# A change to a kernel

A Trainium2 kernel in raw Bass for eight cores. Each change is traced through the code before it is run; then its result is given, and at the end why.

## The inputs

From the reference program:

~~~python
kernel_name = 'mk_xattn_ffn_d2_seqx_r4_f62a4c'
~~~

The reference program's inputs, by name, type and shape, before any split over the cores:

~~~text
x: float32 [8, 256, 256]
ctx_1024: float32 [8, 256, 256]
mask_BxSxS2_bf0: bool [8, 256, 256]
L0_xattn_Wq: float32 [256, 256]
L0_xattn_bq: float32 [256]
L0_xattn_Wk: float32 [256, 256]
L0_xattn_bk: float32 [256]
L0_xattn_Wv: float32 [256, 256]
L0_xattn_bv: float32 [256]
L0_xattn_Wo: float32 [256, 256]
L0_xattn_bo: float32 [256]
L0_xattn_rel_k_table: float32 [33, 16]
L0_xattn_rel_v_table: float32 [33, 16]
L0_ffn_W_router: float32 [256, 4]
L0_ffn_W1: float32 [4, 256, 1024]
L0_ffn_b1: float32 [4, 1024]
L0_ffn_Wo: float32 [1024, 256]
L0_ffn_bo: float32 [256]
L0_ffn_ln_gamma: float32 [256]
L0_ffn_ln_beta: float32 [256]
L1_xattn_Wq: float32 [256, 256]
L1_xattn_Wk: float32 [256, 256]
L1_xattn_Wv: float32 [256, 256]
L1_xattn_Wout: float32 [256, 256]
L1_xattn_b_out: float32 [256]
L1_ffn_weight: float32 [256, 256]
~~~

## The kernel

This version passes the check below. Parts that the changes do not touch are left out, as marked.

~~~python
from contextlib import ExitStack
import numpy as np
import concourse.bass as bass
from concourse import mybir
F32 = mybir.dt.float32
BF16 = mybir.dt.bfloat16
U8 = mybir.dt.uint8
ALU = mybir.AluOpType
ACT = mybir.ActivationFunctionType
AX = mybir.AxisListType
NCORES = 8
P = 128
S, D = 256, 256
H = 16
DK = D // H
H8 = H // 2
T = S // P
C = D // P
E, I = 4, 1024
IC = I // P
R = 16
PARTS = 3
MASKED = 1.0e30
LN_EPS = 1e-5
FFN_EPS = 1e-12
BIT_EPS = 1e-8
ROUND = 1.5 * 2.0 ** 23
ROWS = 32
RG = P // ROWS
G = H // RG
STEPS = ROWS - DK
BAND = 2 * R - 1
JB = 3 * R
WIN = ROWS + JB - 1
MARGIN = R - 1
KPAD = MARGIN + S + 2 * R + 1
SCR = P * (WIN + 1)
PASSES = 4
PAIRS = H // 2
N_PAIRS = PASSES * PAIRS
S_RING, W_RING, WT_RING = 3, 3, 6
TILE = (1, 0)
KEYS = (S, S, S, P)
WARM_UP = 9
SETUP_PACKS = {
# ... lines 46 to 50 left out
CONTEXT_PACKS = {
# ... lines 52 to 54 left out
LATE_PACK = dict(wo0=C * D, wq1=C * D, wo1=C * D, wb=C * D, wr=C * E)
CONSTS = dict(ident=P, mask_q=S, step_k=S, step_v=T * STEPS, tail_mask=JB - BAND, parity=2, firsts=E)
def offsets(pack, at=0):
    out = {}
    for name, n in pack.items():
        out[name] = (at, n)
        at += n
    return out, at
def heads_of(n):
    layer, hp = n // (2 * PAIRS), n % PAIRS
    if layer == 0:
        g = 2 * (hp // RG)
        return (RG * g + hp % RG, RG * (g + 1) + hp % RG)
    return (2 * hp, 2 * hp + 1)
def wt_slot(n):
    return n + n // RG
ON_SCALAR = (0, 3, 4, 9, 10, 12, 15, 16, 17, 18, 21, 22, 23, 24, 25, 28, 29, 30, 31)
SLOTS_ON_SCALAR = {wt_slot(n) for n in ON_SCALAR}
def copies(slot):
    by_scalar = sum(i in SLOTS_ON_SCALAR for i in range(slot + 1))
    return slot + 1 - by_scalar, by_scalar
ORDER_TABLE = """
# ... lines 77 to 114 left out
ORDER = [(step, int(n)) for step, n in (entry.split() for entry in ORDER_TABLE.replace("\n", ",").split(",") if entry.strip())]
NORM_KIND = {"ffn_stats": 1, "ffn_out": 2, "l1_stats": 3, "x3_stats": 4}
NORM_ORDER = [0, 1] + [T * NORM_KIND[step] + t for step, t in ORDER if step in NORM_KIND]
def norm_count(n):
    return NORM_ORDER.index(n) + 1
def _program(nc, x, mask, consts, packs, late, rows_in, b1, w1_in, wf_in, out):
    with ExitStack() as stack:
        def sb(name, shape, dt=F32):
            return stack.enter_context(nc.sbuf_tensor(name, shape, dt))
        def sem(name):
            return stack.enter_context(nc.semaphore(name))
        def dram(name, shape):
            return nc.dram_tensor(name, shape, F32, kind="Internal").ap()
        const_mem = sb("const_mem", [P, sum(CONSTS.values())])
        const_at, _ = offsets(CONSTS)
        def const(name):
            at, n = const_at[name]
            return const_mem[:, at:at + n]
# ... lines 133 to 146 left out
        def setup(name):
            return setup_at[name]
        def chunks(ap, c=C):
            return ap.rearrange("p (c d) -> p c d", c=c)
# ... lines 151 to 154 left out
        def late_w(name):
            at, n = late_at[name]
            return late_mem[:, at:at + n].rearrange("p (c d) -> p c d", c=C)
# ... lines 158 to 178 left out
        band_T = [m.rearrange("p (m q) -> p m q", m=6) for m in (start_mem[:, 0:6 * P], rel1_flat[:, late_at1:late_at1 + 6 * P])]
        fn_T = [chunks(m) for m in (start_mem[:, 6 * P:8 * P], rel1_flat[:, late_at1 + 6 * P:late_at1 + 8 * P])]
        gelu_T = w0_flat[:, 1024:1024 + IC * P].rearrange("p (i s) -> p i s", i=IC)
        q1 = w0_flat[:, 2048:2048 + T * 2 * C * P].rearrange("p (t a o s) -> p t a o s", t=T, a=2, o=C)
        n2_T = chunks(w0_flat[:, 4096:4096 + C * P])
        oh_T = w0_flat[:, 4096 + C * P:4096 + (C + 1) * P].bitcast(BF16).rearrange("p (t s) -> p t s", t=T)
        k0 = sb("k0", [P, RG, G, S])
        k1 = sb("k1", [P, RG, C, S])
        v0 = sb("v0", [P, T, H, ROWS])
        v1 = sb("v1", [P, T, H, ROWS])
        q_plain, XT = chunks(start_mem[:, 0:C * S]), chunks(start_mem[:, C * S:])
        q0 = sb("q0", [P, G, S])
        band = sb("band", [P, T, C, JB, H8])
        sm = sb("sm", [P, S_RING, 2, S])
        wt = sb("wt", [P, WT_RING, T, 2, P])
        wt_flat = wt[:, :, :, :, :].rearrange("p n k i q -> p (n k i q)")
        step_bk = chunks(wt_flat[:, 0:2 * S], 2)
        mx = sb("mx", [P, PASSES, H])
        sums = sb("sums", [P, PASSES, H])
# ... lines 198 to 202 left out
        mask_add = sb("mask_add", [P, T, S])
        def tokens(name):
            return sb(name, [P, T, D])
        X, XN, X1, FN, Y, X2, N2 = [tokens(n) for n in ("X", "XN", "X1", "FN", "Y", "X2", "N2")]
        XB, XG, FB, XB2, X3 = X, X1, FN, X2, Y
        o_ext = [o_ext0[:, :, :], Y[:, :, :].rearrange("p t (g q) -> p (t g) q", q=P)]
        k1_plain = N2
        NORMS = 5 * T
        st6, mv, rs = sb("st6", [P, NORMS, 6]), sb("mv", [P, NORMS, 2]), sb("rs", [P, NORMS])
        oh, lg, lmax = sb("oh", [P, P]), sb("lg", [P, E]), sb("lmax", [P, 2])
        am = sb("am", [P, T, 3])
        a_q, a_qT = start_mem[:, 0:D // 2].bitcast(BF16), chunks(start_mem[:, D // 2:D].bitcast(BF16))
        wsum, wscale = sb("wsum", [P, 2]), sb("wscale", [P, 1])
        ones, minus_half = sb("ones", [P, 1]), sb("minus_half", [P, 1])
        gate = sb("gate", [P, N_PAIRS + NORMS])
        PS = stack.enter_context(nc.psum_tensor("PS", [P, 8, 512], F32))
        PT, PO, SIDE_A, SIDE_B = 3, 5, 6, 7
        XT_BANK, Q_BANK, K0_BANK = (3, 7), ((4, 2), (3, 1)), (0, 4)
        K1_BANK, V1_BANK = 2, 0
        OUT = (SIDE_A, SIDE_B)
        CHAIN_A, CHAIN_B = (SIDE_A, 0), (SIDE_B, 1)
        DOWN, N2T, Q1 = ((2, 0), (SIDE_A, 0)), ((PT, 0), (SIDE_A, C * P)), ((PT + 1, 0), (SIDE_B, 0))
        def bank(n):
            return PS[:, n, :]
        def wait_copied(engine, slot):
            for signal, count in zip(wt_sbuf, copies(slot)):
                if count:
                    engine.wait_ge(signal, count)
        def copy_of(n):
            nk = KEYS[n // PAIRS] // P
            return wt[:, n % WT_RING, 0:nk, :, :], bank(PT + wt_slot(n) % 2).rearrange("p (i k q) -> p k i q", i=2, k=T)[:, 0:nk, :, :]
        def part(at, n):
            return PS[:, at[0], at[1]:at[1] + n]
        e_scr = [dram(f"e_scr{t}", (SCR * H,)) for t in range(T)]
        w_scr = [dram(f"w_scr{t}", (SCR * H,)) for t in range(T)]
        def skewed(scr, first=0, last=JB):
            return bass.AP(scr.tensor, first * H8, [[(WIN + 1) * H8, P], [SCR * H8, C], [1, (last - first) * H8]])
        def window(scr, g, first=0, halves=C):
            return bass.AP(scr.tensor, (first * SCR + ROWS * g * WIN + ROWS * g) * H8, [[WIN * H8, ROWS], [SCR * H8, halves], [1, WIN * H8]])
        x_loaded = [sem(f"x_loaded{u}") for u in range(T)]
# ... lines 243 to 245 left out
        b1_loaded, mask_loaded, w1_loaded, wf_loaded = sem("b1_loaded"), sem("mask_loaded"), sem("w1_loaded"), sem("wf_loaded")
        scr_zeroed, stored = sem("scr_zeroed"), sem("stored")
        band_written = [sem(f"band_written{t}") for t in range(T)]
        rel_loaded = [sem(f"rel_loaded{t}") for t in range(T)]
        w_written = [sem(f"w_written{t}") for t in range(T)]
        band_loaded = [sem(f"band_loaded{t}") for t in range(T)]
        k0_zeroed, k1_zeroed, w0_zeroed, v1_zeroed = [sem(f"k0_zeroed{half}") for half in range(2)], sem("k1_zeroed"), sem("w0_zeroed"), sem("v1_zeroed")
        k1_spread = sem("k1_spread")
        var_ready, rs_ready = sem("var_ready"), sem("rs_ready")
        ones_made = sem("ones_made")
        zeros_made, pool_consts, pool_order, dve_order = sem("zeros_made"), sem("pool_consts"), sem("pool_order"), sem("dve_order")
        xn_ready, xT_psum, xT_sbuf = sem("xn_ready"), sem("xT_psum"), sem("xT_sbuf")
        q1_sbuf = sem("q1_sbuf")
        q_psum, q_sbuf, qr_psum, band_copied, tail_made = sem("q_psum"), sem("q_sbuf"), sem("qr_psum"), sem("band_copied"), sem("tail_made")
        bd_ready, mx_ready, qx_psum, q0_ready = sem("bd_ready"), sem("mx_ready"), sem("qx_psum"), sem("q0_ready")
        k0_ready = [sem(f"k0_ready{half}") for half in range(2)]
        k0_psum, v0_psum, v0_ready = sem("k0_psum"), sem("v0_psum"), sem("v0_ready")
        k1_psum, k1_ready, v1_psum, v1_ready = sem("k1_psum"), sem("k1_ready"), sem("v1_psum"), sem("v1_ready")
        wscale_ready = sem("wscale_ready")
        abs_made, wb_ready, xb_ready, mask_ready = sem("abs_made"), sem("wb_ready"), sem("xb_ready"), sem("mask_ready")
        scores_psum, scored, exped, wt_psum, weighed = [sem(n) for n in ("scores_psum", "scored", "exped", "wt_psum", "weighed")]
# ... lines 267 to 276 left out
        block = stack.enter_context(nc.Block())
        def of_tile(u):
            return slice(TILE[u] * P, (TILE[u] + 1) * P)
        def tile(ap, u):
            return ap[of_tile(u), :]
        @block.sync
        def _(sp):
            def load_pack(n):
                sp.dma_start(pack_at[n], packs[n]).then_inc(pack_loaded[n], 16)
            for u in range(T):
                sp.dma_start(X[:, u, :], tile(x, u)).then_inc(x_loaded[u], 16)
            sp.dma_start(const_mem[:, :], consts).then_inc(const_loaded, 16)
            for n in ("q", "k", "c", "x"):
                load_pack(n)
            sp.dma_start(b1_sb[:, :], b1.rearrange("e (c i) -> (e c) i", i=E * I // P)).then_inc(b1_loaded, 16)
            sp.wait_ge(k0_zeroed[0], 1)
            for u in range(T):
                sp.dma_start(skewed(e_scr[u], JB, WIN + 1), k0[:, 0, 0:2, :]).then_inc(scr_zeroed, 16)
            def windows(u, origin):
                for g in range(RG):
                    k = TILE[u] * P + ROWS * g - origin
                    yield g, slice(ROWS * g, ROWS * (g + 1)), slice(k, k + WIN)
            for u in range(T):
                sp.wait_ge(band_copied, u + 1)
                sp.wait_ge(tail_made, u + 1)
                sp.dma_start(skewed(e_scr[u]), band[:, u, :, :, :].rearrange("p o j h -> p o (j h)")).then_inc(band_written[u], 16)
                sp.wait_ge(zeros_made, u + 1)
                sp.wait_ge(scr_zeroed, 16 * T)
                sp.wait_ge(band_written[u], 16)
                for g, queries, keys in windows(u, 0):
                    sp.dma_start(rel[u][queries, :, keys, :].rearrange("p o k h -> p o (k h)"), window(e_scr[u], g)).then_inc(rel_loaded[u], 16)
            load_pack("v")
            load_pack("r")
            sp.dma_start(late_mem[:, :], late).then_inc(late_loaded, 16)
            for u in range(T):
                sp.dma_start(mask_u8[:, u, :], tile(mask, u)).then_inc(mask_loaded, 16)
            sp.wait_ge(b1_zeroed, 1)
            for i in range(PARTS):
                sp.wait_ge(b1_split, 2 * i + 1)
                sp.dma_start(b1_parts[ROWS * i:ROWS * i + E, :], b1_cut[:, i, :]).then_inc(b1_ready, 16)
            for step, u in ORDER:
                if step == "unload" and u < 2 * T:
                    t, half = u // 2, u % 2
                    sp.wait_ge(exped, RG * (u + 1))
                    for g, queries, keys in windows(t, MARGIN - key0[t]):
                        sp.dma_start(window(w_scr[t], g, half, 1), probs0[t][queries, half:half + 1, keys, :].rearrange("p o k h -> p o (k h)")).then_inc(w_written[t], 16)
                    sp.wait_ge(w_written[t], 16 * RG * (half + 1))
                    sp.dma_start(band[:, t, half, :, :].rearrange("p j h -> p (j h)"),
                                 bass.AP(w_scr[t].tensor, half * SCR * H8, [[(WIN + 1) * H8, P], [1, JB * H8]])).then_inc(band_loaded[t], 16)
                    if u == 2 * T - 1:
                        sp.wait_ge(k1_ready, 1)
                        sp.wait_ge(k1_zeroed, 1)
                        for r in range(RG):
                            own = slice(ROWS * r, ROWS * (r + 1))
                            sp.dma_start(k1[own, r, :, :], k1_plain[own, :, :]).then_inc(k1_spread, 16)
                elif step == "finish":
                    sp.wait_ge(out_ready, u + 1)
                    sp.dma_start(tile(out, u), N2[:, u, :]).then_inc(stored, 16)
            sp.wait_ge(stored, 16 * T)
        @block.gpsimd
        def _(pool):
            Gp = nc.gpsimd
            def deviation(n):
                pool.wait_ge(var_ready, norm_count(n))
                Gp.tensor_tensor(rs[:, n:n + 1], rs[:, n:n + 1], minus_half[:, :], ALU.pow).then_inc(rs_ready, 1)
            Gp.memset(ones[:, :], 1.0).then_inc(ones_made, 1)
            Gp.memset(minus_half[:, :], -0.5).then_inc(ones_made, 1)
            Gp.memset(k0[:, 2:RG, :, :], 0.0).then_inc(k0_zeroed[1], 1)
            Gp.memset(w0[:, :, S:, :], 0.0).then_inc(w0_zeroed, 1)
            pool.wait_ge(ones_made, 2)
            for u in range(T):
                deviation(u)
            Gp.memset(rel0[:, :, :, :], 0.0).then_inc(zeros_made, 1)
            Gp.memset(rel1[:, :, :, :], 0.0).then_inc(zeros_made, 1)
            Gp.memset(v1[:, :, :, :], 0.0).then_inc(v1_zeroed, 1)
            Gp.memset(k1[:, :, :, :], 0.0).then_inc(k1_zeroed, 1)
            pool.wait_ge(const_loaded, 16)
            Gp.tensor_copy(v0[:, :, :, DK:ROWS], step_v.unsqueeze(2).broadcast_to([P, T, H, STEPS])).then_inc(pool_consts, 1)
            Gp.tensor_copy(ident_bf[:, :], ident).then_inc(pool_consts, 1)
            Gp.memset(b1_parts[:, :], 0.0).then_inc(b1_zeroed, 1)
            Gp.memset(oh[:, :], 0.0).then_inc(oh_zeroed, 1)
            pool.wait_ge(b1_loaded, 16)
            for i in range(PARTS):
                Gp.tensor_copy(b1_cut[:, i, :], b1_sb[:, :]).then_inc(b1_split, 1)
                if i + 1 < PARTS:
                    pool.wait_ge(b1_split, 2 * i + 1)
                    Gp.tensor_tensor(b1_sb[:, :], b1_sb[:, :], b1_cut[:, i, :], ALU.subtract).then_inc(b1_split, 1)
                    pool.wait_ge(b1_split, 2 * i + 2)
            pool.wait_ge(pack_loaded["r"], 16)
            Gp.tensor_tensor(dv[:, :, :].rearrange("p a b -> p (a b)"), setup("dv_plus"), setup("dv_minus"), ALU.subtract).then_inc(pool_consts, 1)
            Gp.tensor_tensor(mxv[:, :, :].rearrange("p a b -> p (a b)"), setup("mxv_plus"), setup("mxv_minus"), ALU.subtract).then_inc(pool_consts, 1)
            pool.wait_ge(pool_consts, 4)
            pool.wait_ge(v0_ready, 1)
            pool.wait_ge(k0_ready[1], 2 * RG)
            def load_expert(e):
                pool.dma_start(w1[:, e, :, :], w1_in[e].rearrange("(c p) i -> p c i", p=P)).then_inc(w1_loaded, 16)
            load_expert(0)
            pool.wait_ge(w_written[0], 16 * RG * C)
            pool.dma_start(rows[:, :, :].rearrange("p r d -> p (r d)"), rows_in.partition_broadcast(P)).then_inc(rows_loaded, 16)
            for e in range(1, E):
                load_expert(e)
            pool.wait_ge(rows_loaded, 16)
            pool.wait_ge(xn_ready, T)
            Gp.tensor_tensor(XB[:, :, :], X[:, :, :], rows[:, BO0:BO0 + 1, :].broadcast_to([P, T, D]), ALU.add).then_inc(xb_ready, 1)
            pool.wait_ge(mask_loaded, 16 * T)
            Gp.tensor_scalar(mask_add[:, :, :], mask_u8[:, :, :], MASKED, None, ALU.mult).then_inc(pool_order, 1)
            pool.wait_ge(pool_order, 1)
            for u in range(T):
                Gp.affine_select(out=mask_add[:, u, :], in_=mask_add[:, u, :], compare_op=ALU.is_ge, fill=MASKED,
                                 base=TILE[u] * P, pattern=[[-1, S]], channel_multiplier=1).then_inc(mask_ready, 1)
            def add_row(dst, src, row, t):
                return Gp.tensor_tensor(dst[:, t, :], src[:, t, :], rows[:, row, :], ALU.add)
            for step, t in ORDER:
# ... lines 390 to 399 left out
                elif step == "l1_in":
                    pool.wait_ge(n2_ready, t + 1)
                    add_row(XB2, X2, BO1, t).then_inc(xb2_ready, 1)
        @block.scalar
        def _(act):
            A = nc.scalar
            def copy(dst, src):
                return A.activation(dst, src, ACT.Copy)
            for u in range(T):
                act.wait_ge(xT_psum, u + 1)
                copy(XT[:, :, of_tile(u)], chunks(bank(XT_BANK[u])[:, 0:C * P])).then_inc(xT_sbuf, 1)
            act.wait_ge(pack_loaded["q"], 16)
            for u in range(T):
                act.wait_ge(q_psum, C * u + 1)
                A.activation(q_plain[:, 0, of_tile(u)], bank(Q_BANK[u][0])[:, 0:P], ACT.Identity, bias=setup("bq")[:, 0:1]).then_inc(q_sbuf, 1)
            for t in range(T):
                act.wait_ge(qr_psum, t + 1)
                copy(band[:, t, :, 0:BAND, :], bank(5 + t).rearrange("p (o r h) -> p o r h", o=C, h=H8)[:, :, 0:BAND, :]).then_inc(band_copied, 1)
            for half in range(2):
                act.wait_ge(k0_zeroed[half], 1)
            act.wait_ge(pack_loaded["k"], 16)
            act.wait_ge(k0_psum, 2)
            for r in range(RG):
                own = slice(ROWS * r, ROWS * (r + 1))
                for g in range(2, G):
                    A.activation(k0[own, r, g, :], chunks(bank(K0_BANK[1]))[own, g - 2, :], ACT.Identity, bias=setup("bk")[own, g:g + 1]).then_inc(k0_ready[1], 1)
            for step, n in ORDER:
                if step == "scores":
                    a = n // PAIRS
                    act.wait_ge(scored, n + 1)
                    if n == 0:
                        act.wait_ge(w0_zeroed, 1)
                    if n - W_RING >= T * PAIRS:
                        act.wait_ge(wt_psum, wt_slot(n - W_RING) + 1)
                    for i, h in enumerate(heads_of(n)):
                        nk = KEYS[a]
# ... lines 436 to 439 left out
                elif step == "probs_T" and n in ON_SCALAR:
                    act.wait_ge(wt_psum, wt_slot(n) + 1)
                    if n >= WT_RING:
                        act.wait_ge(weighed, (n - WT_RING) // RG + 1)
                    copy(*copy_of(n)).then_inc(wt_sbuf[1], 1)
                elif step == "keys1":
                    act.wait_ge(k1_psum, 1)
                    copy(k1_plain[:, :, :], chunks(bank(K1_BANK))).then_inc(k1_ready, 1)
                elif step == "values1":
                    act.wait_ge(v1_psum, 1)
                    act.wait_ge(v1_zeroed, 1)
                    for a in range(2):
                        ins = copy(v1[:, :, :, :].rearrange("p k (h a) d -> p k h a d", a=2)[:, :, :, a, a * DK:(a + 1) * DK],
                                   bank(V1_BANK).rearrange("p (k h a d) -> p k h a d", k=T, a=2, d=DK)[:, :, :, a, :])
                    ins.then_inc(v1_ready, 1)
                elif step == "band_T":
                    act.wait_ge(bandT_psum, n + 1)
                    copy(band_T[n][:, 0:4, :], bank(CHAIN_A[n]).rearrange("p (m q) -> p m q", m=4))
                    copy(band_T[n][:, 4:6, :], bank(CHAIN_B[n])[:, 0:2 * P].rearrange("p (m q) -> p m q", m=2)).then_inc(bandT_sbuf, 1)
                elif step == "ffn_in":
                    act.wait_ge(fnT_psum, n + 1)
                    copy(fn_T[n], bank(CHAIN_A[n])[:, 0:C * P].rearrange("p (c s) -> p c s", c=C)).then_inc(fnT_sbuf, 1)
                elif step == "gelu":
                    act.wait_ge(h_psum, (n + 1) * IC // 2)
                    half = n % 2
                    if n >= 2:
                        act.wait_ge(ffn_psum, n - 1)
                    A.activation(gelu_T[:, half * 4:half * 4 + 4, :], bank(SIDE_A + half).rearrange("p (i s) -> p i s", i=4), ACT.Gelu).then_inc(gelu_done, 1)
                elif step == "l1_in":
# ... lines 469 to 471 left out
        def _(dve):
            V = nc.vector
            done = [0]
            def after(ins):
                done[0] += 1
                ins.then_inc(dve_order, 1)
                dve.wait_ge(dve_order, done[0])
            def norm_stats(src, n):
                after(V.bn_stats(st6[:, n, :], src))
                V.memset(gate[:, n:n + 1], 0.0)
                after(V.bn_aggr(mv[:, n, :], st6[:, n, :]))
                V.tensor_scalar(rs[:, n:n + 1], mv[:, n, 1:2], FFN_EPS if n // T == NORM_KIND["ffn_out"] else LN_EPS, None, ALU.add).then_inc(var_ready, 1)
            def normed(dst, src, n):
                dve.wait_ge(rs_ready, norm_count(n))
                return V.tensor_scalar(dst, src, mv[:, n, 0:1], rs[:, n:n + 1], ALU.subtract, ALU.mult)
            V.memset(k0[:, 0:2, :, :], 0.0).then_inc(k0_zeroed[0], 1)
            for u in range(T):
                dve.wait_ge(x_loaded[u], 16)
                norm_stats(X[:, u, :], u)
            for u in range(T):
                normed(XN[:, u, :], X[:, u, :], u).then_inc(xn_ready, 1)
            dve.wait_ge(pack_loaded["q"], 16)
            V.tensor_tensor(setup("bd_plus"), setup("bd_plus"), setup("bd_minus"), ALU.subtract).then_inc(bd_ready, 1)
            for u in range(T):
                dve.wait_ge(q_psum, C * u + 2)
                V.tensor_scalar(q_plain[:, 1, of_tile(u)], bank(Q_BANK[u][1])[:, 0:P], setup("bq")[:, 1:2], None, ALU.add).then_inc(q1_sbuf, 1)
            dve.wait_ge(const_loaded, 16)
            dve.wait_ge(pack_loaded["k"], 16)
            for g in range(2):
                ins = V.tensor_scalar(step_bk[:, g, :], step_k, setup("bk")[:, g:g + 1], None, ALU.add)
            after(ins)
            def clipped(u):
                dve.wait_ge(band_copied, u + 1)
                for o in range(C):
                    last = bank(5 + u).rearrange("p (o r h) -> p o r h", o=C, h=H8)[:, o, BAND:BAND + 1, :]
                    ins = V.tensor_tensor(band[:, u, o, BAND:JB, :], last.broadcast_to([P, JB - BAND, H8]),
                                          tail_mask.unsqueeze(2).broadcast_to([P, JB - BAND, H8]), ALU.mult)
                ins.then_inc(tail_made, 1)
            clipped(0)
            dve.wait_ge(pack_loaded["x"], 16)
            V.tensor_tensor(setup("mx_plus"), setup("mx_plus"), setup("mx_minus"), ALU.subtract).then_inc(mx_ready, 1)
            after(V.tensor_tensor(setup("vrow_a"), setup("vrow_a"), setup("vrow_b"), ALU.add))
            dve.wait_ge(scr_zeroed, 16 * T)
            for half in range(2):
                dve.wait_ge(k0_zeroed[half], 1)
            for half in range(2):
                if half == 0:
                    dve.wait_ge(k0_psum, 1)
                    for r in range(RG):
                        own = slice(ROWS * r, ROWS * (r + 1))
                        V.tensor_tensor(k0[own, r, 0:2, :], chunks(bank(K0_BANK[0]))[own, :, :], step_bk[own, :, :], ALU.add).then_inc(k0_ready[0], 1)
                    clipped(1)
                dve.wait_ge(qx_psum, half + 1)
                V.tensor_tensor(q0[:, 2 * half:2 * half + 2, :], chunks(bank((7, 3)[half])), mask_q.unsqueeze(1).broadcast_to([P, 2, S]), ALU.mult).then_inc(q0_ready, 1)
            def ternary_weight():
                dve.wait_ge(wscale_ready, 1)
                after(V.reciprocal(wsum[:, 1:2], wscale[:, :]))
                after(V.tensor_scalar(wb, wb, wsum[:, 1:2], ROUND, ALU.mult, ALU.add))
                after(V.tensor_scalar(wb, wb, -ROUND, 1.0, ALU.add, ALU.min))
                V.tensor_scalar(wb_bf[:, :, :], wb, -1.0, None, ALU.max).then_inc(wb_ready, 1)
            for step, n in ORDER:
                if step == "scores":
# ... lines 534 to 540 left out
                            dve.wait_ge(mask_ready, T)
                    if n >= S_RING:
                        dve.wait_ge(exped, n - S_RING + 1)
                    V.memset(gate[:, NORMS + n:NORMS + n + 1], 0.0)
                    for i, h in enumerate(heads_of(n)):
                        added = rel[u][:, h // H8, MARGIN:MARGIN + S, h % H8] if a < T else mask_add[:, u, 0:nk]
                        ins = V.tensor_tensor_reduce(out=sm[:, n % S_RING, i, 0:nk], in0=bank(n % S_RING)[:, i * S:i * S + nk], in1=added, scale=1.0,
                                                     scalar=3.0e38, op0=ALU.add, op1=ALU.min, accum_out=mx[:, a, h:h + 1])
                    ins.then_inc(scored, 1)
                elif step == "values0":
                    dve.wait_ge(v0_psum, 1)
                    V.tensor_tensor(v0[:, :, :, 0:DK], bank(5).rearrange("p (k h d) -> p k h d", k=T, d=DK),
                                    setup("vrow_a").rearrange("p (h d) -> p h d", d=DK).unsqueeze(1).broadcast_to([P, T, H, DK]), ALU.add).then_inc(v0_ready, 1)
                elif step == "probs_T" and n not in ON_SCALAR:
                    dve.wait_ge(wt_psum, wt_slot(n) + 1)
                    if n >= WT_RING:
                        dve.wait_ge(weighed, (n - WT_RING) // RG + 1)
                    V.tensor_copy(*copy_of(n)).then_inc(wt_sbuf[0], 1)
                elif step == "sums":
# ... lines 560 to 624 left out
                elif step == "ffn_out":
# ... lines 626 to 631 left out
                    dve.wait_ge(xg_ready, n + 1)
                    V.scalar_tensor_tensor(out=X2[:, n, :], in0=Y[:, n, :], scalar=rs[:, 4 + n:5 + n], in1=XG[:, n, :], op0=ALU.mult, op1=ALU.add).then_inc(x2_ready, 1)
                elif step == "l1_stats":
                    dve.wait_ge(x2_ready, n + 1)
                    norm_stats(X2[:, n, :], 6 + n)
                elif step == "l1_in":
                    if n == 0:
                        dve.wait_ge(k1_spread, 16 * RG)
                    normed(N2[:, n, :], X2[:, n, :], 6 + n).then_inc(n2_ready, 1)
                elif step == "l1_q":
                    dve.wait_ge(q1_psum, n + 1)
                    for a in range(2):
                        ins = V.tensor_scalar(q1[:, n, a, :, :], part(Q1[n], C * P).rearrange("p (o s) -> p o s", o=C), parity[:, a:a + 1], None, ALU.mult)
                    if n == 0:
                        V.tensor_scalar(wscale[:, :], bank(PT + 1)[:, C * P:C * P + 1], 1.0 / (D * D), BIT_EPS, ALU.mult, ALU.add).then_inc(wscale_ready, 1)
                    ins.then_inc(q1_ready, 1)
                    if n == 0:
                        ternary_weight()
                elif step == "out1":
                    dve.wait_ge(y1_psum, n + 1)
                    dve.wait_ge(xb2_ready, n + 1)
                    V.tensor_tensor(X3[:, n, :], bank(OUT[n])[:, 2 * P:4 * P], XB2[:, n, :], ALU.add).then_inc(x3_ready, 1)
                elif step == "x3_stats":
                    dve.wait_ge(x3_ready, n + 1)
# ... lines 656 to 679 left out
        def _(pe):
            TE = nc.tensor
            def accumulate(dst, pairs, **kw):
                for i, (lhsT, rhs) in enumerate(pairs):
                    ins = TE.matmul(dst, lhsT, rhs, start=i == 0, stop=i == len(pairs) - 1, **kw)
                return ins
            def keep_warm(free_bank, products):
                for _ in range(products):
                    TE.matmul(bank(free_bank)[:, 0:P], ones[:, :].broadcast_to([P, P]), ones[:, :].broadcast_to([P, P]), start=True, stop=True)
# ... lines 689 to 702 left out
            def band_scores(u):
                pe.wait_ge(q_sbuf, u + 1)
                pe.wait_ge(q1_sbuf, u + 1)
                for o in range(C):
                    ins = TE.matmul(bank(5 + u)[:, o * D:(o + 1) * D], q_plain[:, o, of_tile(u)], setup("bd_plus"), start=True, stop=True)
                ins.then_inc(qr_psum, 1)
# ... lines 709 to 711 left out
            def keys0(half):
                for gg in range(2):
                    g = 2 * half + gg
                    ins = accumulate(bank(K0_BANK[half])[:, gg * S:(gg + 1) * S], [(wk0[:, c, g * P:(g + 1) * P], ctxT[:, c, :]) for c in range(C)] + [(ident, step_k)] * half)
                ins.then_inc(k0_psum, 1)
# ... lines 717 to 724 left out
            def values(dst, w):
                for kt in range(T):
                    ins = accumulate(dst[:, kt * D:(kt + 1) * D], [(ctxT[:, c, kt * P:(kt + 1) * P], w[:, c, :]) for c in range(C)])
                return ins
            for step, n in ORDER:
                if step == "scores":
                    a = n // PAIRS
                    u, nk = a % T, KEYS[a]
                    if n == 0:
                        pe.wait_ge(q0_ready, 1)
                        pe.wait_ge(k0_ready[0], RG)
                    elif n == RG:
                        pe.wait_ge(q0_ready, 2)
                        pe.wait_ge(k0_ready[1], 2 * RG)
                    elif n == T * PAIRS:
                        pe.wait_ge(k1_spread, 16 * RG)
                        pe.wait_ge(v1_ready, 1)
                    if n % PAIRS == 0 and a >= T:
                        pe.wait_ge(q1_ready, u + 1)
                    if n >= S_RING:
                        pe.wait_ge(scored, n - S_RING + 1)
                    for i, h in enumerate(heads_of(n)):
                        if a < T:
                            q, k = q0[:, h // RG, of_tile(u)], k0[:, h % RG, h // RG, :]
                        else:
                            q, k = q1[:, u, h % 2, h // H8, :], k1[:, h % H8 // 2, h // H8, 0:nk]
                        ins = TE.matmul(bank(n % S_RING)[:, i * S:i * S + nk], q, k, start=True, stop=True)
                    ins.then_inc(scores_psum, 1)
                elif step == "values0":
                    pe.wait_ge(band_copied, 1)
                    pe.wait_ge(tail_made, 1)
                    values(bank(5), wv0).then_inc(v0_psum, 1)
                elif step == "keys1":
                    pe.wait_ge(pack_loaded["v"], 16)
                    pe.wait_ge(scored, T * PAIRS - 1)
                    for o in range(C):
                        ins = accumulate(bank(K1_BANK)[:, o * S:(o + 1) * S], [(wk1[:, c, o * P:(o + 1) * P], ctxT[:, c, :]) for c in range(C)])
                    ins.then_inc(k1_psum, 1)
                elif step == "values1":
                    pe.wait_ge(scored, T * PAIRS)
                    values(bank(V1_BANK), wv1).then_inc(v1_psum, 1)
                elif step == "probs_T":
                    a = n // PAIRS
                    slot = wt_slot(n)
                    pe.wait_ge(exped, n + 1)
                    if slot >= 2:
                        wait_copied(pe, slot - 2)
                    elif slot == 1:
                        pe.wait_ge(k0_ready[1], 2 * RG)
                    for i, h in enumerate(heads_of(n)):
                        for kt in range(KEYS[a] // P):
                            src = probs0[a][:, h // H8, key0[a] + kt * P:key0[a] + (kt + 1) * P, h % H8] if a < T else probs1[:, n % W_RING, i, kt * P:(kt + 1) * P]
                            ins = TE.transpose(bank(PT + slot % 2)[:, (i * T + kt) * P:(i * T + kt + 1) * P], src, ident)
                    ins.then_inc(wt_psum, 1)
                elif step == "weigh":
                    a, half = n // 2, n % 2
                    wait_copied(pe, wt_slot(RG * n + RG - 1))
                    if n == 0:
                        pe.wait_ge(v0_ready, 1)
                        pe.wait_ge(pool_consts, 1)
                    else:
                        pe.wait_ge(unloaded, n)
                    nk = KEYS[a] // P
                    for i in range(2):
                        for kt in range(nk):
                            for r in range(RG):
                                pair = RG * n + r
                                h = heads_of(pair)[i]
                                g = h // RG if a < T else half
                                v = (v0 if a < T else v1)[:, kt, h, :]
                                first, last = kt == 0 and (a < T or i == 0), kt == nk - 1 and (a < T or i == 1)
                                ins = TE.matmul(bank(PO)[ROWS * r:ROWS * (r + 1), g * P:(g + 1) * P], v, wt[:, pair % WT_RING, kt, i, :],
                                                start=first, stop=last, skip_group_check=True)
                    ins.then_inc(weighed, 1)
                elif step == "inverse":
                    slot, half = n * (RG + 1) + RG, n % 2
                    pe.wait_ge(inv_ready, n + 1)
                    wait_copied(pe, slot - 2)
                    TE.transpose(bank(PT + slot % 2)[:, 0:P], inv[:, half * H8:(half + 1) * H8, :].rearrange("p h d -> p (h d)"), ident).then_inc(wt_psum, 1)
                elif step == "band_T":
                    if n == 1:
# ... lines 806 to 885 left out
def image(a):
    return np.ascontiguousarray(a.reshape(-1, P, a.shape[1]).transpose(1, 0, 2).reshape(P, -1))
def constants():
    part, q = np.arange(P), np.arange(S)
    d, b = part % ROWS, part % ROWS - DK
    k = np.arange(S)
    mask_q = np.where(d[:, None] < DK, 1.0, q[None, :] // R == b[:, None])
    step_k = np.where(d[:, None] < DK, 0.0, k[None, :] >= R * b[:, None] + BAND)
    step_v = (np.arange(T)[None, :, None] * P + part[:, None, None]) >= R * np.arange(STEPS)[None, None, :] + BAND
    tail_mask = (part % R)[:, None] + np.arange(BAND, JB)[None, :] < JB - 2
    parity = np.where((part // DK % 2)[:, None] == np.arange(2)[None, :], -DK ** -0.5, 0.0)
    firsts = np.broadcast_to(np.arange(E, 0, -1), (P, E))
    made = dict(ident=np.eye(P), mask_q=mask_q, step_k=step_k, step_v=step_v.reshape(P, -1), tail_mask=tail_mask, parity=parity, firsts=firsts)
    return np.concatenate([made[n] for n in CONSTS], axis=1).astype(np.float32)
def kernel(**inputs):
# ... lines 901 to 904 left out
    last = 2 * R
    def zeros(*shape):
        return np.zeros(shape, np.float32)
# ... lines 908 to 913 left out
        half, r = h // RG, h % RG
# ... lines 915 to 927 left out
    bk = zeros(H, ROWS)
# ... lines 929 to 946 left out
    for core in range(NCORES):
        own = {"x": np.ascontiguousarray(w["x"][core]), "mask": np.ascontiguousarray(w["mask_BxSxS2_bf0"][core])}
# ... lines 949 to 953 left out
    def given(n):
        a = maps[0][f"in_{n}"]
        return nc.dram_tensor(f"in_{n}", a.shape, mybir.dt.from_np(a.dtype), kind="ExternalInput").ap()
    result = nc.dram_tensor("out", (S, D), F32, kind="ExternalOutput").ap()
# ... lines 958 to 962 left out
~~~

## The check

Each version is built for the chip and then run in the instruction-level simulator with its race detector on. The run must end, and the outputs must be finite and agree with the reference within bounds. A version can fail by a data race, a semaphore race, a deadlock, NaN or inf, wrong values, a read of memory that it has not written, or a refusal by the build. The simulator fills memory that was never written with NaN and refuses most reads of bytes that still belong to an earlier tile. The race detector takes semaphore waits and drains, with what follows from them, as order. Queue order serves between TensorE's matmuls and transposes, except in the row-tile case below; on another engine it does not order a compute instruction's write after an earlier compute instruction's read, whatever the distance. It also counts as data races, when nothing orders them, two engines on one PSUM bank and 32-partition quadrant, reads included; two matmuls from different row tiles of one tiling mode into one bank and quadrant; and two Pool instructions in which different Q7 cores both read or both write the same 16 partitions, the cores being counted from each operand's start partition. A wait on an engine's compute instruction covers its earlier compute instructions. Most reads of SBUF or PSUM bytes last written under another tensor's name are refused, padding included.

## Change 1, to the kernel above

~~~diff
--- before.py
+++ after.py
@@ -182,8 +182,8 @@
         q1 = w0_flat[:, 2048:2048 + T * 2 * C * P].rearrange("p (t a o s) -> p t a o s", t=T, a=2, o=C)
         n2_T = chunks(w0_flat[:, 4096:4096 + C * P])
         oh_T = w0_flat[:, 4096 + C * P:4096 + (C + 1) * P].bitcast(BF16).rearrange("p (t s) -> p t s", t=T)
-        k0 = sb("k0", [P, RG, G, S])
-        k1 = sb("k1", [P, RG, C, S])
+        k0 = sb("k0", [P, G, S])
+        k1 = sb("k1", [P, C, S])
         v0 = sb("v0", [P, T, H, ROWS])
         v1 = sb("v1", [P, T, H, ROWS])
         q_plain, XT = chunks(start_mem[:, 0:C * S]), chunks(start_mem[:, C * S:])
@@ -206,7 +206,6 @@
         X, XN, X1, FN, Y, X2, N2 = [tokens(n) for n in ("X", "XN", "X1", "FN", "Y", "X2", "N2")]
         XB, XG, FB, XB2, X3 = X, X1, FN, X2, Y
         o_ext = [o_ext0[:, :, :], Y[:, :, :].rearrange("p t (g q) -> p (t g) q", q=P)]
-        k1_plain = N2
         NORMS = 5 * T
         st6, mv, rs = sb("st6", [P, NORMS, 6]), sb("mv", [P, NORMS, 2]), sb("rs", [P, NORMS])
         oh, lg, lmax = sb("oh", [P, P]), sb("lg", [P, E]), sb("lmax", [P, 2])
@@ -249,8 +248,7 @@
         rel_loaded = [sem(f"rel_loaded{t}") for t in range(T)]
         w_written = [sem(f"w_written{t}") for t in range(T)]
         band_loaded = [sem(f"band_loaded{t}") for t in range(T)]
-        k0_zeroed, k1_zeroed, w0_zeroed, v1_zeroed = [sem(f"k0_zeroed{half}") for half in range(2)], sem("k1_zeroed"), sem("w0_zeroed"), sem("v1_zeroed")
-        k1_spread = sem("k1_spread")
+        w0_zeroed, v1_zeroed = sem("w0_zeroed"), sem("v1_zeroed")
         var_ready, rs_ready = sem("var_ready"), sem("rs_ready")
         ones_made = sem("ones_made")
         zeros_made, pool_consts, pool_order, dve_order = sem("zeros_made"), sem("pool_consts"), sem("pool_order"), sem("dve_order")
@@ -289,9 +287,9 @@
             for n in ("q", "k", "c", "x"):
                 load_pack(n)
             sp.dma_start(b1_sb[:, :], b1.rearrange("e (c i) -> (e c) i", i=E * I // P)).then_inc(b1_loaded, 16)
-            sp.wait_ge(k0_zeroed[0], 1)
-            for u in range(T):
-                sp.dma_start(skewed(e_scr[u], JB, WIN + 1), k0[:, 0, 0:2, :]).then_inc(scr_zeroed, 16)
+            sp.wait_ge(v1_zeroed, 1)
+            for u in range(T):
+                sp.dma_start(skewed(e_scr[u], JB, WIN + 1), v1[:, 0, :, :].rearrange("p h d -> p (h d)")).then_inc(scr_zeroed, 16)
             def windows(u, origin):
                 for g in range(RG):
                     k = TILE[u] * P + ROWS * g - origin
@@ -323,12 +321,6 @@
                     sp.wait_ge(w_written[t], 16 * RG * (half + 1))
                     sp.dma_start(band[:, t, half, :, :].rearrange("p j h -> p (j h)"),
                                  bass.AP(w_scr[t].tensor, half * SCR * H8, [[(WIN + 1) * H8, P], [1, JB * H8]])).then_inc(band_loaded[t], 16)
-                    if u == 2 * T - 1:
-                        sp.wait_ge(k1_ready, 1)
-                        sp.wait_ge(k1_zeroed, 1)
-                        for r in range(RG):
-                            own = slice(ROWS * r, ROWS * (r + 1))
-                            sp.dma_start(k1[own, r, :, :], k1_plain[own, :, :]).then_inc(k1_spread, 16)
                 elif step == "finish":
                     sp.wait_ge(out_ready, u + 1)
                     sp.dma_start(tile(out, u), N2[:, u, :]).then_inc(stored, 16)
@@ -341,15 +333,12 @@
                 Gp.tensor_tensor(rs[:, n:n + 1], rs[:, n:n + 1], minus_half[:, :], ALU.pow).then_inc(rs_ready, 1)
             Gp.memset(ones[:, :], 1.0).then_inc(ones_made, 1)
             Gp.memset(minus_half[:, :], -0.5).then_inc(ones_made, 1)
-            Gp.memset(k0[:, 2:RG, :, :], 0.0).then_inc(k0_zeroed[1], 1)
             Gp.memset(w0[:, :, S:, :], 0.0).then_inc(w0_zeroed, 1)
             pool.wait_ge(ones_made, 2)
             for u in range(T):
                 deviation(u)
             Gp.memset(rel0[:, :, :, :], 0.0).then_inc(zeros_made, 1)
             Gp.memset(rel1[:, :, :, :], 0.0).then_inc(zeros_made, 1)
-            Gp.memset(v1[:, :, :, :], 0.0).then_inc(v1_zeroed, 1)
-            Gp.memset(k1[:, :, :, :], 0.0).then_inc(k1_zeroed, 1)
             pool.wait_ge(const_loaded, 16)
             Gp.tensor_copy(v0[:, :, :, DK:ROWS], step_v.unsqueeze(2).broadcast_to([P, T, H, STEPS])).then_inc(pool_consts, 1)
             Gp.tensor_copy(ident_bf[:, :], ident).then_inc(pool_consts, 1)
@@ -367,7 +356,7 @@
             Gp.tensor_tensor(mxv[:, :, :].rearrange("p a b -> p (a b)"), setup("mxv_plus"), setup("mxv_minus"), ALU.subtract).then_inc(pool_consts, 1)
             pool.wait_ge(pool_consts, 4)
             pool.wait_ge(v0_ready, 1)
-            pool.wait_ge(k0_ready[1], 2 * RG)
+            pool.wait_ge(k0_ready[1], 2)
             def load_expert(e):
                 pool.dma_start(w1[:, e, :, :], w1_in[e].rearrange("(c p) i -> p c i", p=P)).then_inc(w1_loaded, 16)
             load_expert(0)
@@ -415,14 +404,10 @@
             for t in range(T):
                 act.wait_ge(qr_psum, t + 1)
                 copy(band[:, t, :, 0:BAND, :], bank(5 + t).rearrange("p (o r h) -> p o r h", o=C, h=H8)[:, :, 0:BAND, :]).then_inc(band_copied, 1)
-            for half in range(2):
-                act.wait_ge(k0_zeroed[half], 1)
             act.wait_ge(pack_loaded["k"], 16)
             act.wait_ge(k0_psum, 2)
-            for r in range(RG):
-                own = slice(ROWS * r, ROWS * (r + 1))
-                for g in range(2, G):
-                    A.activation(k0[own, r, g, :], chunks(bank(K0_BANK[1]))[own, g - 2, :], ACT.Identity, bias=setup("bk")[own, g:g + 1]).then_inc(k0_ready[1], 1)
+            for g in range(2, G):
+                A.activation(k0[:, g, :], chunks(bank(K0_BANK[1]))[:, g - 2, :], ACT.Identity, bias=setup("bk")[:, g:g + 1]).then_inc(k0_ready[1], 1)
             for step, n in ORDER:
                 if step == "scores":
                     a = n // PAIRS
@@ -444,10 +429,10 @@
                     copy(*copy_of(n)).then_inc(wt_sbuf[1], 1)
                 elif step == "keys1":
                     act.wait_ge(k1_psum, 1)
-                    copy(k1_plain[:, :, :], chunks(bank(K1_BANK))).then_inc(k1_ready, 1)
+                    copy(k1[:, :, :], chunks(bank(K1_BANK))).then_inc(k1_ready, 1)
                 elif step == "values1":
                     act.wait_ge(v1_psum, 1)
-                    act.wait_ge(v1_zeroed, 1)
+                    act.wait_ge(scr_zeroed, 16 * T)
                     for a in range(2):
                         ins = copy(v1[:, :, :, :].rearrange("p k (h a) d -> p k h a d", a=2)[:, :, :, a, a * DK:(a + 1) * DK],
                                    bank(V1_BANK).rearrange("p (k h a d) -> p k h a d", k=T, a=2, d=DK)[:, :, :, a, :])
@@ -484,7 +469,7 @@
             def normed(dst, src, n):
                 dve.wait_ge(rs_ready, norm_count(n))
                 return V.tensor_scalar(dst, src, mv[:, n, 0:1], rs[:, n:n + 1], ALU.subtract, ALU.mult)
-            V.memset(k0[:, 0:2, :, :], 0.0).then_inc(k0_zeroed[0], 1)
+            V.memset(v1[:, :, :, :], 0.0).then_inc(v1_zeroed, 1)
             for u in range(T):
                 dve.wait_ge(x_loaded[u], 16)
                 norm_stats(X[:, u, :], u)
@@ -511,15 +496,10 @@
             dve.wait_ge(pack_loaded["x"], 16)
             V.tensor_tensor(setup("mx_plus"), setup("mx_plus"), setup("mx_minus"), ALU.subtract).then_inc(mx_ready, 1)
             after(V.tensor_tensor(setup("vrow_a"), setup("vrow_a"), setup("vrow_b"), ALU.add))
-            dve.wait_ge(scr_zeroed, 16 * T)
-            for half in range(2):
-                dve.wait_ge(k0_zeroed[half], 1)
             for half in range(2):
                 if half == 0:
                     dve.wait_ge(k0_psum, 1)
-                    for r in range(RG):
-                        own = slice(ROWS * r, ROWS * (r + 1))
-                        V.tensor_tensor(k0[own, r, 0:2, :], chunks(bank(K0_BANK[0]))[own, :, :], step_bk[own, :, :], ALU.add).then_inc(k0_ready[0], 1)
+                    V.tensor_tensor(k0[:, 0:2, :], chunks(bank(K0_BANK[0])), step_bk, ALU.add).then_inc(k0_ready[0], 1)
                     clipped(1)
                 dve.wait_ge(qx_psum, half + 1)
                 V.tensor_tensor(q0[:, 2 * half:2 * half + 2, :], chunks(bank((7, 3)[half])), mask_q.unsqueeze(1).broadcast_to([P, 2, S]), ALU.mult).then_inc(q0_ready, 1)
@@ -635,8 +615,6 @@
                     dve.wait_ge(x2_ready, n + 1)
                     norm_stats(X2[:, n, :], 6 + n)
                 elif step == "l1_in":
-                    if n == 0:
-                        dve.wait_ge(k1_spread, 16 * RG)
                     normed(N2[:, n, :], X2[:, n, :], 6 + n).then_inc(n2_ready, 1)
                 elif step == "l1_q":
                     dve.wait_ge(q1_psum, n + 1)
@@ -732,22 +710,23 @@
                     u, nk = a % T, KEYS[a]
                     if n == 0:
                         pe.wait_ge(q0_ready, 1)
-                        pe.wait_ge(k0_ready[0], RG)
+                        pe.wait_ge(k0_ready[0], 1)
                     elif n == RG:
                         pe.wait_ge(q0_ready, 2)
-                        pe.wait_ge(k0_ready[1], 2 * RG)
+                        pe.wait_ge(k0_ready[1], 2)
                     elif n == T * PAIRS:
-                        pe.wait_ge(k1_spread, 16 * RG)
+                        pe.wait_ge(k1_ready, 1)
                         pe.wait_ge(v1_ready, 1)
                     if n % PAIRS == 0 and a >= T:
                         pe.wait_ge(q1_ready, u + 1)
                     if n >= S_RING:
                         pe.wait_ge(scored, n - S_RING + 1)
+                    own = slice(n % RG * ROWS, (n % RG + 1) * ROWS)
                     for i, h in enumerate(heads_of(n)):
                         if a < T:
-                            q, k = q0[:, h // RG, of_tile(u)], k0[:, h % RG, h // RG, :]
+                            q, k = q0[own, h // RG, of_tile(u)], k0[own, h // RG, :]
                         else:
-                            q, k = q1[:, u, h % 2, h // H8, :], k1[:, h % H8 // 2, h // H8, 0:nk]
+                            q, k = q1[own, u, h % 2, h // H8, :], k1[own, h // H8, 0:nk]
                         ins = TE.matmul(bank(n % S_RING)[:, i * S:i * S + nk], q, k, start=True, stop=True)
                     ins.then_inc(scores_psum, 1)
                 elif step == "values0":
@@ -770,7 +749,7 @@
                     if slot >= 2:
                         wait_copied(pe, slot - 2)
                     elif slot == 1:
-                        pe.wait_ge(k0_ready[1], 2 * RG)
+                        pe.wait_ge(k0_ready[1], 2)
                     for i, h in enumerate(heads_of(n)):
                         for kt in range(KEYS[a] // P):
                             src = probs0[a][:, h // H8, key0[a] + kt * P:key0[a] + (kt + 1) * P, h % H8] if a < T else probs1[:, n % W_RING, i, kt * P:(kt + 1) * P]
~~~

### Trace

1. The diff in order.
 - `k0` shrinks from [P,RG,G,S] to [P,G,S], and `k1` from [P,RG,C,S] to [P,C,S].
 - The alias `k1_plain = N2` goes.
 - Semaphores `k0_zeroed`, `k1_zeroed` and `k1_spread` go; `w0_zeroed` and `v1_zeroed` stay.
 - SP: the zero source for `e_scr` becomes `v1[:, 0, :, :]` after `v1_zeroed`; the `k1_spread` DMAs go.
 - Pool: memsets of `k0[:, 2:RG]`, `v1` and `k1` go; the wait on `k0_ready[1]` drops from 8 to 2.
 - ACT: `k0` groups 2 and 3 take one instruction each on 128 partitions; `keys1` writes `k1`; `values1` waits on `scr_zeroed`.
 - DVE: memsets `v1`; writes `k0[:, 0:2, :]` at once; loses the waits on `scr_zeroed`, `k0_zeroed` and `k1_spread`.
 - PE: new counts, and score matmuls contract over 32 partitions `own`.

2. Does the 32-row product equal the old one? Layer 0, n=0: `heads_of` gives (0,4), both with h%RG=0, so `own`=0:32, groups 0 and 1. n=5: hp=5, g=2, heads (9,13), h%4=1, `own`=32:64, groups 2 and 3. n=15: hp=7, heads (11,15), `own`=96:128. Since PAIRS=8 is a multiple of RG=4, n%RG equals h%RG throughout. The old `k0[:, h % RG, h // RG, :]` was zero outside exactly those rows, so the dropped terms were zeros.

3. And layer 1? n=16: heads (0,1), the old index h%H8//2=0, `own`=0:32, o=0. n=21: hp=5, heads (10,11), 10%8//2=1, n%4=1, o=1. n=31: heads (14,15), index 3, `own`=96:128. The two heads inside 32 rows are separated by `parity` in `q1`, which this diff leaves. The sums are unchanged.

4. Are the new operands legal? `q0[own, ...]` and `k0[own, ...]` start together at 0, 32, 64 or 96. The Trainium skill (TensorE) allows row tiles at those starts, taken from the operands' SBUF start partition. The output is [128, nk] from partition 0, at most 256 fp32 inside one bank. The DVE add has one PSUM input, bank 0 as [P,2,256], and one SBUF input `step_bk` [P,2,256]; ACT uses a [P,1] bias. All start at partition 0.

5. Row tiles now differ between neighbouring pairs: can two of them meet in one bank? Pair n uses bank n%3 and row tile n%4. Pairs 0 to 3 use banks 0,1,2,0 with tiles 0,1,2,3. Pair 3 returns to bank 0, but `if n >= S_RING` waits `scored` ≥ 1, and DVE increments it only after reading pair 0. Pair 31 (bank 1, tile 3) waits `scored` ≥ 29, which covers pair 28 (bank 1, tile 0). Within a pair both matmuls share one row tile and go to disjoint columns, with start and stop on each. The PSUM warning about different row tiles in one bank is met by a semaphore each time.

6. What of full-array matmuls in banks 0 to 2? Bank 0 held `keys0(0)`; pair 0 waits `k0_ready[0]`, whose DVE instruction reads it. Banks 2 and 1 held q's second half; DVE's `q1_sbuf` instructions precede that same DVE increment, so pairs 1 and 2 are covered. `keys1` writes bank 2 after `scored` ≥ 15, covering pair 14. `values1` writes bank 0 after `scored` ≥ 16, covering pair 15. Pair 16 waits `k1_ready` and `v1_ready` before pairs 17 and 18 reuse banks 2 and 0. The `keep_warm` calls and the PE lines of the FFN chains are left out, so any meeting there cannot be checked; `keep_warm` uses `ones` on all 128 partitions, not a 32-row tile.

7. Who writes `k0` before the first read? DVE writes groups 0 and 1 on every partition and increments `k0_ready[0]` once; PE waits 1 at n=0. ACT writes groups 2 and 3, two increments; PE waits 2 at n=4. The slot-1 transpose and Pool wait 2 as well. Pairs 0 to 3 touch only groups 0 and 1, and pairs 4 to 7 only 2 and 3. No zero fill is needed, since nothing unwritten is read, and each count is the total of its increments.

8. `k1`: ACT copies bank 2 into all of `k1` [P,2,256], increments `k1_ready` once, and PE waits 1 at n=16. For KEYS[3]=128 the slice 0:128 lies inside. No spread DMA remains to wait for.

9. Is the zero source sound? The skewed destination runs (WIN+1-JB)*H8 = 32*8 = 256 floats in each of C=2 blocks, 512 per partition. `v1[:, 0, :, :]` flattened is 16*32 = 512, all zeros after the DVE memset that SP waits for. The destination AP is [128,2,256] and the source [128,512]: the counts and row-major order agree. Whether `dma_start` demands equal ranks is not shown by any printed line.

10. Can ACT overwrite `v1` while those DMAs read it? `values1` waits `scr_zeroed` ≥ 16*T = 32, the full count of both DMAs. The DMAs follow SP's `v1_zeroed` wait, so the memset is ordered too. The two copies fill d 0:16 of even heads and 16:32 of odd heads; the other halves keep DVE's zeros. Both semaphores rise early, so no cycle arises.

11. What did the removed waits also cover? DVE's `scr_zeroed` wait protected `k0` from being rewritten during the DMAs; `k0` is no longer a source. The `k0_zeroed` waits covered the memsets that went. ACT's old Pool `v1_zeroed` also followed the `rel` memsets, but SP still waits `zeros_made` before loading `rel`. Pool's remaining instructions keep their own counts.

12. `k1_spread` in DVE's `l1_in` guarded `N2` against the spread reads; `keys1` no longer touches `N2`, so `normed` is its first printed writer. It also implied that `w_written` was complete, which matters for `q1` inside `w0_flat`. SP still waits `w_written[t]` at 16*RG*(half+1) before each `band_loaded` DMA, and the band result feeds the layer-0 output that leads to `q1`. The lines that consume `band_loaded` are left out; Pool also waits `w_written[0]` ≥ 128 before `rows`, which precedes `xb_ready`. No printed path loses its order.

13. `step_bk` lies in `wt` slot 0: is it reused too soon? The first copy to `wt` needs `wt_psum`, hence `exped`, `scored` and pair 0, which waits `k0_ready[0]`, the increment of the instruction that reads `step_bk`. Closed.

14. Weighing: no printed fault stands. Unseen are the warm-up banks and the builder's view of a rank-2 source against a rank-3 destination. The riskiest new access is the row-tiled score write into a three-bank ring, closed by `pe.wait_ge(scored, n - S_RING + 1)`. The forecast is a pass.

Verdict before the run: it passes the check (chance of passing: 77 in 100).

### Result

The version passed the check. It also gave the right result on a Trainium2 chip.

## Why change 1 passed

A near version failed with a data race:

~~~text
PsumBankConflict: PSUM bank conflict (core 0): PE WRITE(PS) and the earlier PE WRITE(PS) both use PSUM bank 0, partitions 0-31, and nothing orders them: the earlier instruction is PE instruction #40 and engine PE is only synchronized with PE instructions through #31. PSUM collision: two Tensor Engine matmuls from different row tiles (stationary operands at SBUF partitions 0 and 96, tiling mode 32x128) write the same PSUM bank quadrant (partitions 0-127 and 0-127) without ordering. The PE array runs different row tiles of one tiling mode concurrently; on trn2 this is NRT error 1004 (PSUM_COLLISION) at 4 or more fp32 columns per matmul and silently wrong sums at 1-2 columns.
[cut]
~~~

From that version to this one (the hunks that bear on the fault; one other is left out):

~~~diff
--- before.py
+++ after.py
@@ -64,16 +64,7 @@
     layer, hp = n // (2 * PAIRS), n % PAIRS
     if layer == 0:
-        return (2 * hp, 2 * hp + 1)
-    first = 4 * (hp // 2) + hp % 2
-    return (first, first + 2)
-def row_group(n, h):
-    return h % RG if n < T * PAIRS else h % H8 // 2
-def half_bank(n, i):
-    at = 2 * (n % S_RING) + i
-    return at % S_RING, at // S_RING
-def place_of(layer, half, r, turn):
-    if layer == 0:
-        return 2 * turn + r // 2, r % 2, RG * (2 * half + turn) + r
-    return 2 * (r // 2) + turn, r % 2, H8 * half + 2 * r + turn
+        g = 2 * (hp // RG)
+        return (RG * g + hp % RG, RG * (g + 1) + hp % RG)
+    return (2 * hp, 2 * hp + 1)
 def wt_slot(n):
     return n + n // RG
@@ -233,7 +224,4 @@
         def bank(n):
             return PS[:, n, :]
-        def scores_at(n, i):
-            b, half = half_bank(n, i)
-            return bank(b)[:, half * S:(half + 1) * S]
         def wait_copied(engine, slot):
             for signal, count in zip(wt_sbuf, copies(slot)):
@@ -537,5 +525,5 @@
                     for i, h in enumerate(heads_of(n)):
                         added = rel[u][:, h // H8, MARGIN:MARGIN + S, h % H8] if a < T else mask_add[:, u, 0:nk]
-                        ins = V.tensor_tensor_reduce(out=sm[:, n % S_RING, i, 0:nk], in0=scores_at(n, i)[:, 0:nk], in1=added, scale=1.0,
+                        ins = V.tensor_tensor_reduce(out=sm[:, n % S_RING, i, 0:nk], in0=bank(n % S_RING)[:, i * S:i * S + nk], in1=added, scale=1.0,
                                                      scalar=3.0e38, op0=ALU.add, op1=ALU.min, accum_out=mx[:, a, h:h + 1])
                     ins.then_inc(scored, 1)
@@ -734,11 +722,11 @@
                     if n >= S_RING:
                         pe.wait_ge(scored, n - S_RING + 1)
+                    own = slice(n % RG * ROWS, (n % RG + 1) * ROWS)
                     for i, h in enumerate(heads_of(n)):
-                        own = slice(ROWS * row_group(n, h), ROWS * (row_group(n, h) + 1))
                         if a < T:
                             q, k = q0[own, h // RG, of_tile(u)], k0[own, h // RG, :]
                         else:
                             q, k = q1[own, u, h % 2, h // H8, :], k1[own, h // H8, 0:nk]
-                        ins = TE.matmul(scores_at(n, i)[:, 0:nk], q, k, start=True, stop=True)
+                        ins = TE.matmul(bank(n % S_RING)[:, i * S:i * S + nk], q, k, start=True, stop=True)
                     ins.then_inc(scores_psum, 1)
                 elif step == "values0":
~~~

Score matmuls now contract over 32 rows, so they run as row tiles. The PSUM page says different row tiles cannot use one bank at once and software must order them. The likeliest break was therefore two row tiles meeting in one bank.

Here `own = slice(n % RG * ROWS, (n % RG + 1) * ROWS)` gives both matmuls of a pair one row tile, and both write `bank(n % S_RING)`. The next pair in that bank is n+3, a different row tile, and `pe.wait_ge(scored, n - S_RING + 1)` makes PE wait until DVE has read pair n, hence until pair n's matmuls have completed.

The near version took the row group per head and the bank from `half_bank`: at = 2*(n%3)+i, bank at%3. Pair 0 got banks 0 and 1, pair 1 banks 2 and 0, pair 2 banks 1 and 2. So neighbouring pairs shared a bank, while pair 1 had no `scored` wait at all. The heads of pairs 0 and 1, (0,1) and (2,3), have `h % RG` 0,1 and 2,3: head 0 at partitions 0-31 and head 3 at 96-127, both in bank 0. The message reports row tiles 0 and 96 in bank 0, which fits these two matmuls; it gives only instruction numbers (#40 for the earlier write, #31 for the last one PE is synchronized with) and no pair, so which pair it was is likely rather than shown.

The trace in hindsight. The forecast was right; step 5 decided it, with the ring wait and one row tile per pair. Step 12's "`normed` is its first printed writer" holds for the printed lines, which is all it claims; Steps 6 and 12 rested on left-out lines (`keep_warm`, the FFN chains, the consumer of `band_loaded`), and step 9 on an unprinted rank rule. The pass settles that the builder takes the rank-2 source, and that the checker found no unordered meeting in the left-out lines. The chip run gave the right result too.

To carry over. When a matmul's contraction is cut to row tiles, list which row tile writes each PSUM bank and check that a wait or an explicit drain separates any two different tiles of one tiling mode in one bank and quadrant; queue order on TensorE does not serve there.
